# PSUM bank assignment of the attention-mix stage in a hand-synchronised GNN and layer-norm kernel, with the score stage's bank wait and the ScalarE view of the mix result

A Trainium2 kernel in raw Bass, reviewed for correctness before it was run.

## The reference

~~~python
import numpy as np
import jax
import jax.numpy as jnp
def _softmax(x, axis=-1):
    return jax.nn.softmax(x, axis=axis)
def _gelu(x):
    return jax.nn.gelu(x, approximate=True)
def _silu(x):
    return jax.nn.silu(x)
def _sigmoid(x):
    return jax.nn.sigmoid(x)
def _layernorm(x, axis=-1, eps=1e-05):
    m = jnp.mean(x, axis=axis, keepdims=True)
    v = jnp.var(x, axis=axis, keepdims=True)
    return (x - m) / jnp.sqrt(v + eps)
def _scatter_add(tgt, idx, src, axis=0):
    return tgt.at[idx].add(src)
def _segment_sum(src, seg, n):
    return jax.ops.segment_sum(src, seg, n)
kernel_name = 'mk_adj_resnorm_d1_adj_r2_e5d22d'
def setup_inputs(seed: int=0):
    np.random.seed(seed)
    _w = jnp.asarray
    def _rec_inputs():
        import jax
        import jax.numpy as jnp
        _gk = jax.random.key(seed)
        x = 0.0002141 + 1 * jax.random.normal(jax.random.fold_in(_gk, 1), (128, 64, 384), jnp.float32)
        _a = jax.random.bernoulli(jax.random.fold_in(_gk, 2), 0.125, (128, 64, 64))
        _a = jnp.logical_or(_a, jnp.swapaxes(_a, -1, -2))
        _a = jnp.logical_or(_a, jnp.eye(64, dtype=bool))
        adj = _a.astype(jnp.int32)
        return (x, adj)
    x, adj = _rec_inputs()
    def _L0_gnn_setup():
        import jax, jax.numpy as jnp
        import numpy as np
        B, S, HID, DEP, DS, NTYPES = (8, 128, 384, 64, 384, 45)
        NEG = -1000000000.0
        key = jax.random.key(seed)
        ks = jax.random.split(key, 10)
        sc = lambda fan_in: 1.0 / np.sqrt(fan_in)
        return {'h': jax.random.normal(ks[0], (B, S, HID), dtype=jnp.float32), 'dep_type_matrix': jax.random.randint(ks[1], (B, S, S), 0, NTYPES), 'dep_emb_table': jax.random.normal(ks[2], (NTYPES, DEP), dtype=jnp.float32), 'W1_w': jax.random.normal(ks[3], (HID + DEP, DS), dtype=jnp.float32) * sc(HID + DEP), 'W1_b': jnp.zeros((DS,), dtype=jnp.float32), 'W2_w': jax.random.normal(ks[4], (HID + DEP, DS), dtype=jnp.float32) * sc(HID + DEP), 'W2_b': jnp.zeros((DS,), dtype=jnp.float32), 'gcn_w': jax.random.normal(ks[5], (HID, HID), dtype=jnp.float32) * sc(HID), 'gcn_b': jnp.zeros((HID,), dtype=jnp.float32), 'Wo_w': jax.random.normal(ks[6], (DS, HID), dtype=jnp.float32) * sc(DS), 'Wo_b': jnp.zeros((HID,), dtype=jnp.float32)}
    _L0_gnn_all = _L0_gnn_setup()
    _L0_gnn_in = {k: v for k, v in _L0_gnn_all.items() if k in ('dep_emb_table', 'W1_w', 'W1_b', 'W2_w', 'W2_b', 'gcn_w', 'gcn_b', 'Wo_w', 'Wo_b')}
    del _L0_gnn_all
    return {'x': x, 'adj': adj, 'L0_gnn_dep_emb_table': _L0_gnn_in['dep_emb_table'], 'L0_gnn_W1_w': _L0_gnn_in['W1_w'], 'L0_gnn_W1_b': _L0_gnn_in['W1_b'], 'L0_gnn_W2_w': _L0_gnn_in['W2_w'], 'L0_gnn_W2_b': _L0_gnn_in['W2_b'], 'L0_gnn_gcn_w': _L0_gnn_in['gcn_w'], 'L0_gnn_gcn_b': _L0_gnn_in['gcn_b'], 'L0_gnn_Wo_w': _L0_gnn_in['Wo_w'], 'L0_gnn_Wo_b': _L0_gnn_in['Wo_b']}
def reference(x, adj, L0_gnn_dep_emb_table, L0_gnn_W1_w, L0_gnn_W1_b, L0_gnn_W2_w, L0_gnn_W2_b, L0_gnn_gcn_w, L0_gnn_gcn_b, L0_gnn_Wo_w, L0_gnn_Wo_b):
    import jax
    import jax.numpy as jnp
    def _L0_gnn_ref(h, dep_type_matrix, dep_emb_table, W1_w, W1_b, W2_w, W2_b, gcn_w, gcn_b, Wo_w, Wo_b):
        import jax, jax.numpy as jnp
        import numpy as np
        B, S, HID, DEP, DS, NTYPES = (8, 128, 384, 64, 384, 45)
        NEG = -1000000000.0
        adj = dep_type_matrix != 0
        dep_emb = dep_emb_table[dep_type_matrix]
        hi_t = jnp.einsum('bid,de->bie', h, W1_w[:HID])[:, :, None, :] + jnp.einsum('bijd,de->bije', dep_emb, W1_w[HID:]) + W1_b
        hj_t = jnp.einsum('bjd,de->bje', h, W2_w[:HID])[:, None, :, :] + jnp.einsum('bijd,de->bije', dep_emb, W2_w[HID:]) + W2_b
        relevance = jnp.sum(hi_t * hj_t, axis=-1)
        masked = jnp.where(adj, relevance, NEG)
        A = jax.nn.softmax(masked, axis=2)
        h_syn = h
        for _ in range(1):
            aggregated = jnp.einsum('bij,bjd->bid', A, h_syn)
            h_syn = jax.nn.relu(aggregated @ gcn_w + gcn_b)
        return h_syn @ Wo_w + Wo_b
    x = _layernorm(x + _L0_gnn_ref(x, adj, L0_gnn_dep_emb_table, L0_gnn_W1_w, L0_gnn_W1_b, L0_gnn_W2_w, L0_gnn_W2_b, L0_gnn_gcn_w, L0_gnn_gcn_b, L0_gnn_Wo_w, L0_gnn_Wo_b), axis=-1)
    return x
_drawn_inputs = setup_inputs
def setup_inputs(seed=0):
    import zlib
    import numpy as np
    out = dict(_drawn_inputs(seed))
    spreads = {'L0_gnn_W1_b': (0.0, 0.1),
     'L0_gnn_W2_b': (0.0, 0.1),
     'L0_gnn_gcn_b': (0.0, 0.1),
     'L0_gnn_Wo_b': (0.0, 0.1)}
    factors = {}
    for name, (base, spread) in spreads.items():
        noise = np.random.default_rng([zlib.crc32(name.encode()), seed]).standard_normal(out[name].shape)
        drawn = base * np.exp(spread * noise) if base else spread * noise
        out[name] = jnp.asarray(drawn.astype(out[name].dtype))
    for name, factor in factors.items():
        out[name] = (out[name] * factor).astype(out[name].dtype)
    return out
~~~

## The kernel before

This version failed with a data race:

~~~text
PsumBankConflict: PSUM bank conflict (core 0): PE WRITE(banks) and the earlier PE WRITE(banks) both use PSUM bank 5, partitions 0-31, and nothing orders them: the earlier instruction is PE instruction #175 and engine PE is only synchronized with PE instructions through #151. PSUM collision: two Tensor Engine matmuls from different row tiles (stationary operands at SBUF partitions 64 and 0, tiling mode 64x64) write the same PSUM bank quadrant (partitions 0-63 and 0-63) without ordering. The PE array runs different row tiles of one tiling mode concurrently; on trn2 this is NRT error 1004 (PSUM_COLLISION) at 4 or more fp32 columns per matmul and silently wrong sums at 1-2 columns. Order the two with a semaphore wait, or put them on different banks. (neuron-cc's scheduler fences such pairs, in a pass concourse does not run; Tile serializes the accesses to each PSUM bank.)
Prior Instruction I-439 :  PE Matmult out=[dt.float32@banks_set+3008:[[4096, 64], [1, 64]]] in=[dt.float32@at_sb_set+33216:[[512, 64], [1, 64]], dt.float32@hg_sb_set+198531:[[3080, 64], [1, 64]]] start_tensor_calc=True stop_tensor_calc=True tile_size=(64, 64) tile_position=(64, 0) 
Current Instruction I-457 :  PE Matmult out=[dt.float32@banks_set+2560:[[4096, 64], [1, 64]]] in=[dt.float32@at_sb_set:[[512, 64], [1, 64]], dt.float32@hg_sb_set+256:[[3080, 64], [1, 64]]] start_tensor_calc=True stop_tensor_calc=True tile_size=(64, 64) tile_position=(0, 0) 
~~~

Parts that the change does not touch are left out, as marked.

~~~python
from contextlib import ExitStack
import concourse.bass as bass
from concourse import mybir
F32 = mybir.dt.float32
F32R = mybir.dt.float32r
I32 = mybir.dt.int32
ALU = mybir.AluOpType
ACT = mybir.ActivationFunctionType
AX_X = mybir.AxisListType.X
AX_XY = mybir.AxisListType.XY
P = 128
NEG = 1.0e9
EPS = 1e-5
WARM_UP = 3
def gnn_layernorm_kernel(nc, x, x_t, adj, adj_t, edge, biases, w1_t, w2_t, gcn_w, wo_w, wo_b, out):
    HID, TOKENS = x_t.shape
    NODES = adj.shape[2]
    EDIM, NTYPES = edge.shape[0], edge.shape[1] - 2 * HID
    C = HID // P
    PAIRS = 4
    GT = PAIRS * P
    GROUPS = TOKENS // GT
    HALVES = PAIRS // 2
    HW = HID + 2
    MIX = PAIRS * NODES
    assert 2 * NODES == P and GROUPS % 2 == 0 and GROUPS >= 4
    x_rows = x.rearrange("b n d -> (b n) d").rearrange("(g q p) d -> g p q d", q=PAIRS, p=P)
    out_rows = out.rearrange("b n d -> (b n) d").rearrange("(g q p) d -> g p q d", q=PAIRS, p=P)
# ... lines 29 to 35 left out
    with ExitStack() as ctx:
        def sb(name, shape, dt=F32):
            return ctx.enter_context(nc.sbuf_tensor(name, shape, dt))
        def sem(name):
            return ctx.enter_context(nc.semaphore(name))
# ... lines 41 to 58 left out
        gcn_hi = sb("gcn_hi", [P, C, HW], F32R)
        gcn_lo = sb("gcn_lo", [P, C, HW], F32R)
        wo_hi = sb("wo_hi", [P, C, HID], F32R)
        wo_lo = sb("wo_lo", [P, C, HID], F32R)
        xt_sb = sb("xt_sb", [P, 2, C, GT])
        xt_hi = sb("xt_hi", [P, 2, C, GT], F32R)
        xt_lo = sb("xt_lo", [P, 2, C, GT], F32R)
        x_sb = sb("x_sb", [P, 2, PAIRS, HID])
        adj_sb = sb("adj_sb", [P, 2, PAIRS, NODES], I32)
        neg_sb = sb("neg_sb", [P, 2, PAIRS, NODES])
        gt_sb = sb("gt_sb", [P, C, GT])
        hg_sb = sb("hg_sb", [P, 2, PAIRS, HID + 1])
        srow = sb("srow", [P, PAIRS])
        rel = sb("rel", [P, PAIRS, NODES])
        nmax = sb("nmax", [P, PAIRS])
        prob = sb("prob", [P, PAIRS, NODES])
        psum_row = sb("psum_row", [P, PAIRS])
        rsum = sb("rsum", [P, PAIRS])
        attn = sb("attn", [P, PAIRS, P])
        at_sb = sb("at_sb", [P, GT])
        hs_sb = sb("hs_sb", [P, C, GT])
        hs_hi = sb("hs_hi", [P, C, GT], F32R)
        hs_lo = sb("hs_lo", [P, C, GT], F32R)
        y_sb = sb("y_sb", [P, 2, PAIRS, HID])
        stats = sb("stats", [P, PAIRS, 6])
        mv = sb("mv", [P, PAIRS, 2])
        veps = sb("veps", [P, PAIRS])
        mhalf = sb("mhalf", [P, PAIRS])
        eps_sb = sb("eps_sb", [P, PAIRS])
        rstd = sb("rstd", [P, PAIRS])
        nmr = sb("nmr", [P, PAIRS])
        adj_max = sb("adj_max", [P, PAIRS, NODES], I32)
        row_max = sb("row_max", [P, 1])
        all_max = sb("all_max", [1, 1])
        general = sb("general", [1, 1], I32)
        kinds = sb("kinds", [P, NTYPES], I32)
        ones = sb("ones", [P, 1])
        c1_all = sb("c1_all", [P, C, NTYPES])
        c2_all = sb("c2_all", [P, C, NTYPES])
        c12_all = sb("c12_all", [P, C, NTYPES])
        u_all = sb("u_all", [P, C, NTYPES])
        r_all = sb("r_all", [P, C, NTYPES])
        k_all = sb("k_all", [P, NTYPES])
        xu_sb = sb("xu_sb", [P, NTYPES])
        xr_sb = sb("xr_sb", [P, NTYPES])
        onehot = sb("onehot", [P, NODES, NTYPES])
        pick_u = sb("pick_u", [P, NODES])
        pick_r = sb("pick_r", [P, P])
        edges = sb("edges", [P, NODES])
        banks = ctx.enter_context(nc.psum_tensor("banks", [P, 8, 512], F32))
        bank = [banks[:, i, :] for i in range(8)]
        PROJ_BANK = bank[0:3]
        VALUE_BANK = [bank[0], bank[1], bank[3], bank[2]]
        OUT_BANK = bank[3:7]
        EVEN_BANK, LAST_BANK, ODD_BANK = 4, 5, 6
        score = bank[7]
        M_BANK = bank[4:7]
        C_BANK = bank[2], bank[7]
        edge_loaded = sem("edge_loaded")
        bias_loaded = sem("bias_loaded")
        w12_loaded = [sem(f"w12_loaded{c}") for c in range(C)]
        gcn_loaded = sem("gcn_loaded")
        wob_loaded = sem("wob_loaded")
        wo_loaded = sem("wo_loaded")
        xt0_loaded = sem("xt0_loaded")
        xt_loaded = [sem(f"xt_loaded{i}") for i in range(2)]
        x_loaded = [sem(f"x_loaded{i}") for i in range(2)]
        adj_loaded = [sem(f"adj_loaded{i}") for i in range(2)]
        stored = [sem(f"stored{i}") for i in range(2)]
        max_zero = sem("max_zero")
        adjmax = sem("adjmax")
        rowmax_ready = sem("rowmax_ready")
        rowmax_mm = sem("rowmax_mm")
        allmax_ready = sem("allmax_ready")
        general_ready = sem("general_ready")
        ident_zero = sem("ident_zero")
        ident_ready = sem("ident_ready")
        attn_zero = sem("attn_zero")
        c2_zero = sem("c2_zero")
        c2_mm = sem("c2_mm")
        c1_mm = sem("c1_mm")
        c2_ready = sem("c2_ready")
        c1_ready = sem("c1_ready")
        xt0_hi = sem("xt0_hi")
        xt0_lo = sem("xt0_lo")
        m_mm = sem("m_mm")
        m_hi_ready = sem("m_hi_ready")
        m_lo_ready = sem("m_lo_ready")
        rk_mm = sem("rk_mm")
        rk_ready = sem("rk_ready")
        gcn_hi_ready = sem("gcn_hi_ready")
        gcn_lo_ready = sem("gcn_lo_ready")
        wo_hi_ready = sem("wo_hi_ready")
        wo_lo_ready = sem("wo_lo_ready")
        xhi = sem("xhi")
        xlo = sem("xlo")
        negm = sem("negm")
        xb = sem("xb")
        proj_mm = sem("proj_mm")
        gt_ready = sem("gt_ready")
        score_mm = sem("score_mm")
        value_mm = sem("value_mm")
        hg_ready = sem("hg_ready")
        srow_ready = sem("srow_ready")
        masked = sem("masked")
        expd = sem("expd")
        normed = sem("normed")
        turn_mm = sem("turn_mm")
        at_ready = sem("at_ready")
        mix_begun = sem("mix_begun")
        mix_mm = sem("mix_mm")
        hsr = sem("hsr")
        hshi = sem("hshi")
        hslo = sem("hslo")
# ... lines 173 to 222 left out
        def half(g, slot):
            return g // 2 if isinstance(g, int) else (g - slot) // 2
        STORES = [HALVES * (GROUPS // 2), HALVES * (GROUPS // 2 - 1) + PAIRS]
        block = ctx.enter_context(nc.Block())
        @block.sync
        def _(sp):
# ... lines 229 to 249 left out
                for par in (1, 0):
                    g = 2 * i + 2 - par
                    sp.wait_ge(score_mm, g)
                    sp.wait_ge(xlo, g)
                    sp.dma_start(xt_sb[:, 1 - par], xt_cols[g + 1]).then_inc(xt_loaded[1 - par], 16)
                    sp.wait_ge(masked, 3 * g)
                    sp.wait_ge(adjmax, g)
                    sp.dma_start(adj_sb[:, 1 - par], adj_rows[g + 1]).then_inc(adj_loaded[1 - par], 16)
                    sp.wait_ge(added, PAIRS * g)
                    sp.dma_start(x_sb[:, 1 - par], x_rows[g + 1]).then_inc(x_loaded[1 - par], 16)
                    for h in range(HALVES):
                        store(g - 1, 1 - par, h)
            for h in range(HALVES):
                sp.wait_ge(y_end, h + 1)
                qs = slice(2 * h, 2 * h + 2)
                sp.dma_start(out_rows[GROUPS - 2][:, qs], y_sb[:, 0, qs]).then_inc(stored[0], 16)
            for q in range(PAIRS):
                if q < 2:
                    sp.wait_ge(y_end, HALVES + q + 1)
                else:
                    sp.wait_ge(y_ready, HALVES * (GROUPS - 2) + q - 1)
                sp.dma_start(out_rows[GROUPS - 1][:, q], y_sb[:, 1, q]).then_inc(stored[1], 16)
            again = is_general(sp)
            for slot in range(2):
                sp.wait_ge(stored[slot], 1 + 16 * STORES[slot])
            with sp.If(again):
                sp.sem_inc(pair_stored, 1)
                with sp.Fori(0, TOKENS // P) as n:
                    sp.wait_ge(pair_stored, 1 + 16 * n)
                    sp.dma_start(xt_sb[:, 0, :, 0:P], xt_pair[n]).then_inc(pair_xt_loaded, 16)
                    sp.dma_start(x_sb[:, 0, 0, :], x_pair[n]).then_inc(pair_x_loaded, 16)
                    sp.dma_start(adj_sb[:, 0, 0, :], adj_pair[n]).then_inc(pair_adj_loaded, 16)
                    sp.dma_start(adj_sb[:, 1, 0, :], adjt_pair[n]).then_inc(pair_adj_loaded, 16)
                    sp.wait_ge(pair_y_ready, n + 1)
                    sp.dma_start(out_pair[n], y_sb[:, 0, 0, :]).then_inc(pair_stored, 16)
                sp.wait_ge(pair_stored, 1 + 16 * (TOKENS // P))
        @block.tensor
        def _(pe):
            def three(acc, a_hi, a_lo, b_hi, b_lo, first, last):
                pe.matmul(acc, a_hi, b_hi, start=first, stop=False)
                pe.matmul(acc, a_hi, b_lo, start=False, stop=False)
                return pe.matmul(acc, a_lo, b_hi, start=False, stop=last)
            def proj(g, par):
                pe.wait_ge(xlo, g + 1)
                for f in range(C):
                    pe.wait_ge(hg_ready, PAIRS if isinstance(g, int) and g == 1 else PAIRS * g + min(f + 1, 2))
                    fs = slice(f * P, (f + 1) * P)
                    for c in range(C):
                        mm = three(PROJ_BANK[f][:, 0:GT], m_hi[:, c, fs], m_lo[:, c, fs],
                                   xt_hi[:, par, c, :], xt_lo[:, par, c, :], c == 0, c == C - 1)
                    mm.then_inc(proj_mm, 1)
            def score_stage(g, par):
                pe.wait_ge(gt_ready, C * (g + 1))
                if not (isinstance(g, int) and g == 0):
                    pe.wait_ge(at_ready, g)
                for q in range(PAIRS):
                    for c in range(C):
                        for h in range(2):
                            ts = slice(q * P + h * NODES, q * P + (h + 1) * NODES)
                            mm = pe.matmul(score[h * NODES:(h + 1) * NODES, ts], gt_sb[:, c, ts],
                                           xt_sb[:, par, c, ts], start=(c == 0), stop=(c == C - 1))
                mm.then_inc(score_mm, 1)
            def value(g, par, q):
                if isinstance(g, int) and g == 0 and q < 2:
                    pe.wait_ge(xt0_lo, 1)
                else:
                    pe.wait_ge(xlo, g + 1)
                if q < 2:
                    if isinstance(g, int) and g == 1:
                        pe.wait_ge(gt_ready, C + q + 1)
                    elif not isinstance(g, int) or g > 0:
                        pe.wait_ge(gt_ready, C * (g - 1) + q + 1)
                elif q == 2 and isinstance(g, int) and g == 1:
                    pe.wait_ge(hg_ready, 3)
                elif q == 3:
                    pe.wait_ge(gt_ready, C * (g + 1))
                ts = slice(q * P, (q + 1) * P)
                for c in range(C):
                    mm = three(VALUE_BANK[q][:, 0:HW], xt_hi[:, par, c, ts], xt_lo[:, par, c, ts],
                               gcn_hi[:, c, :], gcn_lo[:, c, :], c == 0, c == C - 1)
                mm.then_inc(value_mm, 1)
            def turn(g):
                pe.wait_ge(normed, 2 * (g + 1))
                for q in range(PAIRS):
                    mm = pe.transpose(score[:, q * P:(q + 1) * P], attn[:, q, :], ident[:])
                mm.then_inc(turn_mm, 1)
            def mix(g, par):
                pe.wait_ge(at_ready, g + 1)
                pe.wait_ge(hg_ready, PAIRS * (g + 1))
                def pass_of(*streams):
                    for q in range(PAIRS):
                        for f, h, b, at in streams:
                            rows = slice(h * NODES, (h + 1) * NODES)
                            for e in range(2):
                                mm = pe.matmul(
                                    bank[b][e * NODES:(e + 1) * NODES, at + q * NODES:at + (q + 1) * NODES],
                                    hg_sb[rows, par, q, f * P + e * NODES:f * P + (e + 1) * NODES],
                                    at_sb[rows, q * P + h * NODES:q * P + (h + 1) * NODES], start=True, stop=True)
                    return mm
                if not (isinstance(g, int) and g == 0):
                    pe.wait_ge(added, PAIRS * (g - 1) + 3)
                pe.sem_inc(mix_begun, 1)
                pass_of((0, 0, EVEN_BANK, 0), (2, 1, LAST_BANK, MIX))
                if not (isinstance(g, int) and g == 0):
                    pe.wait_ge(added, PAIRS * g)
                    pe.sem_inc(mix_begun, 1)
                pass_of((1, 0, EVEN_BANK, MIX), (0, 1, ODD_BANK, 0))
                pass_of((2, 0, LAST_BANK, 0), (1, 1, ODD_BANK, MIX)).then_inc(mix_mm, 1)
            def out_chunk(g, q, c):
                if c == 0:
                    if q > 0:
                        pe.wait_ge(hsr, C * g + q)
                    elif not (isinstance(g, int) and g == GROUPS - 1):
                        pe.wait_ge(hg_ready, PAIRS * (g + 1) + 3)
                ts = slice(q * P, (q + 1) * P)
                acc = OUT_BANK[q][:, 0:HID]
                pe.wait_ge(hshi, C * g + c + 1)
                pe.matmul(acc, hs_hi[:, c, ts], wo_hi[:, c, :], start=(c == 0), stop=False)
                pe.matmul(acc, hs_hi[:, c, ts], wo_lo[:, c, :], start=False, stop=False)
                if c == 1:
                    pe.wait_ge(hslo1, g + 1)
                else:
                    pe.wait_ge(hslo, 2 * g + (1 if c == 0 else 2))
                mm = pe.matmul(acc, hs_lo[:, c, ts], wo_hi[:, c, :], start=False, stop=(c == C - 1))
                if c == C - 1:
                    mm.then_inc(out_mm, 1)
            def c_stage(n, w, done):
                for c in range(C):
                    mm = pe.matmul(C_BANK[n][:, c:c + 1], w[:, c * P:(c + 1) * P], emb_sb[:, 1:2],
                                   start=True, stop=True)
                mm.then_inc(done, 1)
            pe.wait_ge(attn_zero, 1)
            for _ in range(WARM_UP):
                pe.matmul(OUT_BANK[0][:, 0:HID], attn[:, 0, :], attn[:, 0:C, :].rearrange("p q n -> p (q n)"),
                          start=True, stop=True)
            pe.wait_ge(c2_zero, 1)
            for c in range(C):
                pe.wait_ge(w12_loaded[c], 32)
                for d in range(C):
                    mm = pe.matmul(M_BANK[d][:, 0:HID + 1], w1t_sb[:, c, d * P:(d + 1) * P], w2t_sb[:, c, :],
                                   start=(c == 0), stop=(c == C - 1))
                    if c == 0 and d == 0:
                        pe.wait_ge(edge_loaded, 16)
                        c_stage(1, w2e_sb, c2_mm)
                    if c == C - 1:
                        mm.then_inc(m_mm, 1)
                if c == 0:
                    pe.wait_ge(c2_ready, 1)
                    for d in range(C):
                        pe.matmul(M_BANK[d][:, HID:HID + 1], w1t_sb[:, 0, d * P:(d + 1) * P],
                                  c2_sb[:, 0:1], start=False, stop=False)
            c_stage(0, w1e_sb, c1_mm)
            pe.wait_ge(gcn_lo_ready, 1 + C)
            value(0, 0, 0)
            pe.wait_ge(c1_ready, 1)
            for d in range(C):
                for c in range(C):
                    pe.matmul(score[:, d:d + 1], w2t_sb[:, c, d * P:(d + 1) * P], c1_sb[:, c:c + 1],
                              start=(c == 0), stop=(c == C - 1))
            value(0, 0, 1)
            for c in range(C):
                mm = pe.matmul(score[:, C:C + 1], c1_sb[:, c:c + 1].to_broadcast([P, P]),
# ... lines 412 to 417 left out
            def body(g, par, first, last):
                score_stage(g, par)
                if first:
                    proj(1, 1)
                    pe.wait_ge(ident_ready, 1)
                    pe.wait_ge(wo_lo_ready, 1)
                else:
                    for q in range(PAIRS):
                        for c in range(C):
# ... lines 427 to 448 left out
            pe.wait_ge(rowmax_ready, 1)
            pe.wait_ge(at_ready, GROUPS)
            pe.transpose(score[0:1, 0:P], row_max[:], ident[:]).then_inc(rowmax_mm, 1)
            with pe.If(is_general(pe)):
                for slot in range(2):
                    pe.wait_ge(stored[slot], 1 + 16 * STORES[slot])
                for n, w in enumerate((w1e_sb, w2e_sb)):
                    for c in range(C):
                        mm = pe.matmul(bank[n][:, c * NTYPES:(c + 1) * NTYPES], w[:, c * P:(c + 1) * P], emb_sb,
                                       start=True, stop=True)
                mm.then_inc(c_all_mm, 1)
                pe.wait_ge(c_all_ready, 1)
                pe.wait_ge(c12_ready, 1)
                for n, (w, c_all) in enumerate(((w1t_sb, c2_all), (w2t_sb, c1_all))):
                    for f in range(C):
                        for c in range(C):
                            pe.matmul(bank[2 + n][:, f * NTYPES:(f + 1) * NTYPES], w[:, c, f * P:(f + 1) * P],
                                      c_all[:, c, :], start=(c == 0), stop=(c == C - 1))
                for c in range(C):
                    mm = pe.matmul(bank[4][:, 0:NTYPES], ones[:].to_broadcast([P, P]), c12_all[:, c, :],
                                   start=(c == 0), stop=(c == C - 1))
                mm.then_inc(tables_mm, 1)
                pe.wait_ge(tables_ready, 1)
                with pe.Fori(0, TOKENS // P) as n:
                    pe.wait_ge(pair_xt_loaded, 16 * (n + 1))
                    for f in range(C):
                        for c in range(C):
                            for part in (m_hi, m_lo):
                                pe.matmul(bank[0][:, f * P:(f + 1) * P], f32(part[:, c, f * P:(f + 1) * P]),
                                          xt_sb[:, 0, c, 0:P], start=(c == 0 and part is m_hi),
                                          stop=(c == C - 1 and part is m_lo))
                    for acc, table in ((bank[1][:, 0:HID], gcn_sb), (bank[2][:, 0:NTYPES], u_all),
                                       (bank[3][:, 0:NTYPES], r_all)):
                        for c in range(C):
                            mm = pe.matmul(acc, xt_sb[:, 0, c, 0:P], table[:, c, :],
                                           start=(c == 0), stop=(c == C - 1))
                    mm.then_inc(pair_x_mm, 1)
                    pe.wait_ge(pair_x_ready, n + 1)
                    for c in range(C):
                        pe.matmul(score[:, 0:P], gt_sb[:, c, 0:P], xt_sb[:, 0, c, 0:P], start=(c == 0), stop=False)
                    pe.wait_ge(pair_pick, 6 * n + 3)
                    pe.matmul(score[:, 0:P], pick_r[:], ident[:], start=False, stop=True).then_inc(pair_score_mm, 1)
                    pe.wait_ge(pair_attn, n + 1)
                    pe.transpose(score[:, P:2 * P], attn[:, 0, :], ident[:]).then_inc(pair_turn_mm, 1)
                    pe.wait_ge(pair_at_ready, n + 1)
                    for f in range(C):
                        mm = pe.matmul(bank[4][:, f * P:(f + 1) * P], hg_sb[:, 0, 0, f * P:(f + 1) * P],
                                       at_sb[:, 0:P], start=True, stop=True)
                    mm.then_inc(pair_mix_mm, 1)
                    pe.wait_ge(pair_hs_ready, n + 1)
                    for c in range(C):
                        mm = pe.matmul(bank[5][:, 0:HID], hs_sb[:, c, 0:P], wo_sb[:, c, :],
                                       start=(c == 0), stop=(c == C - 1))
                    mm.then_inc(pair_out_mm, 1)
        @block.scalar
        def _(act):
            act.dma_start(bias_sb[:], biases).then_inc(bias_loaded, 16)
            def split_x(g, slot):
                act.wait_ge(xt_loaded[slot], 16 * (half(g, slot) + 1))
                act.copy(xt_hi[:, slot], xt_sb[:, slot]).then_inc(xhi, 1)
            def project_out(g, chunks=range(C)):
                for f in chunks:
                    act.wait_ge(proj_mm, C * g + f + 1)
                    act.activation(gt_sb[:, f, :], PROJ_BANK[f][:, 0:GT], ACT.Identity,
                                   bias=r_sb[:, f:f + 1]).then_inc(gt_ready, 1)
            def mixed(f):
                if f == 2:
                    halves = banks[:, LAST_BANK, :].rearrange("p (h m) -> p h m", h=2)
                else:
                    halves = banks[:, EVEN_BANK:ODD_BANK + 1:ODD_BANK - EVEN_BANK, f * MIX:(f + 1) * MIX]
                return halves.rearrange("p h (q n) -> p h q n", n=NODES)
            def normalise(g, slot, part, pairs):
                act.wait_ge(nmr_ready, part + 1)
                for q in pairs:
                    a = act.activation(y_sb[:, slot, q, :], y_sb[:, slot, q, :], ACT.Identity,
                                       bias=nmr[:, q:q + 1], scale=rstd[:, q:q + 1])
                a.then_inc(y_end, 1)
            act.wait_ge(xt0_loaded, 16)
            act.copy(xt_hi[:, 0, :, 0:GT // 2], xt_sb[:, 0, :, 0:GT // 2]).then_inc(xt0_hi, 1)
            act.wait_ge(gcn_loaded, 16)
            act.copy(gcn_hi[:, :, 0:HID], gcn_sb[:]).then_inc(gcn_hi_ready, 1)
            act.wait_ge(xt_loaded[0], 16)
            act.copy(xt_hi[:, 0, :, GT // 2:GT], xt_sb[:, 0, :, GT // 2:GT]).then_inc(xhi, 1)
            for d in range(C):
                act.wait_ge(m_mm, d + 1)
                act.copy(gcn_hi[:, d, HID:HW],
                         M_BANK[d][:, HID:HID + 1].to_broadcast([P, 2])).then_inc(gcn_hi_ready, 1)
            for d in range(C):
                act.wait_ge(gcn_lo_ready, d + 2)
                act.copy(m_hi[:, d, :], M_BANK[d][:, 0:HID]).then_inc(m_hi_ready, 1)
            split_x(1, 1)
            act.wait_ge(wo_loaded, 16)
            act.copy(wo_hi[:], wo_sb[:]).then_inc(wo_hi_ready, 1)
            act.wait_ge(rk_ready, 1)
            act.wait_ge(bias_loaded, 16)
            project_out(0)
            def body(g, par, first, last):
                if not first and not last:
                    split_x(g + 1, 1 - par)
                if first:
                    project_out(1, (0,))
                act.wait_ge(masked, 3 * (g + 1))
                for q in range(PAIRS):
                    a = act.activation(prob[:, q, :], rel[:, q, :], ACT.Exp, bias=nmax[:, q:q + 1],
                                       accum_out=psum_row[:, q:q + 1])
                a.then_inc(expd, 1)
                if first:
                    project_out(1, (1, 2))
                act.wait_ge(turn_mm, g + 1)
                act.copy(at_sb[:], score[:, 0:GT]).then_inc(at_ready, 1)
                act.wait_ge(mix_mm, g + 1)
                for f in range(C):
                    act.activation(hs_sb[:, f, :].rearrange("p (q h n) -> p h q n", h=2, n=NODES), mixed(f),
                                   ACT.Relu, bias=gb_sb[:, f:f + 1]).then_inc(hsr, 1)
                if last:
                    normalise(g - 1, 0, 0, (0, 1))
                    normalise(g - 1, 0, 1, (2, 3))
                elif not first:
                    project_out(g + 1)
            run(act, body)
            for q in (0, 1):
                normalise(GROUPS - 1, 1, HALVES + q, (q,))
            with act.If(is_general(act)):
                with act.Fori(0, TOKENS // P) as n:
# ... lines 573 to 578 left out
                    for f in range(C):
                        a = act.activation(hs_sb[:, f, 0:P], bank[4][:, f * P:(f + 1) * P], ACT.Relu,
                                           bias=gb_sb[:, f:f + 1])
                    a.then_inc(pair_hs_ready, 1)
        @block.vector
        def _(dve):
# ... lines 585 to 616 left out
            dve.tensor_tensor(w2t_sb[:, 1:C, HID], C_BANK[1][:, 1:C], b2_sb[:, 1:C], ALU.add).then_inc(c2_ready, 1)
            halves = [slice(0, GT // 2), slice(GT // 2, GT)]
            dve.wait_ge(xt0_hi, 1)
            dve.tensor_tensor(xt_lo[:, 0, :, halves[0]], xt_sb[:, 0, :, halves[0]], f32(xt_hi[:, 0, :, halves[0]]),
                              ALU.subtract).then_inc(xt0_lo, 1)
            dve.wait_ge(gcn_hi_ready, 1)
# ... lines 623 to 630 left out
            dve.wait_ge(xhi, 1)
            dve.tensor_tensor(xt_lo[:, 0, :, halves[1]], xt_sb[:, 0, :, halves[1]], f32(xt_hi[:, 0, :, halves[1]]),
                              ALU.subtract).then_inc(xlo, 1)
            for d in range(C):
# ... lines 635 to 646 left out
            def body(g, par, first, last):
# ... lines 648 to 654 left out
                for q in range(PAIRS):
                    for h in range(2):
                        ps = slice(h * NODES, (h + 1) * NODES)
                        a = dve.scalar_tensor_tensor(
                            rel[ps, q, :], score[ps, q * P + h * NODES:q * P + (h + 1) * NODES],
                            srow[ps, q:q + 1], adj_sb[ps, par, q, :], ALU.add, ALU.mult)
                a.then_inc(masked, 1)
# ... lines 662 to 667 left out
                if first:
                    dve.wait_ge(max_zero, 1)
                else:
                    dve.wait_ge(adjmax, g)
                dve.tensor_tensor(adj_max[:], adj_max[:], adj_sb[:, par], ALU.max).then_inc(adjmax, 1)
# ... lines 673 to 677 left out
                for h in range(2):
                    ps = slice(h * NODES, (h + 1) * NODES)
                    a = dve.tensor_tensor(attn[ps, :, h * NODES:(h + 1) * NODES], prob[ps],
                                          rsum[ps, :].rearrange("p (q o) -> p q o", o=1)
                                          .to_broadcast([NODES, PAIRS, NODES]), ALU.mult)
                a.then_inc(normed, 1)
                if not first:
# ... lines 685 to 692 left out
                elif not last:
# ... lines 694 to 697 left out
                    normalise(g - 1, 1 - par, 2, (2, 3))
                else:
                    moments((2, 3))
                for f in range(C):
                    dve.wait_ge(hsr, C * g + f + 1)
                    dve.tensor_copy(hs_hi[:, f, :], hs_sb[:, f, :]).then_inc(hshi, 1)
                    if (f != 1) if last else (f == 1):
                        dve.wait_ge(hshi, C * g + f + 1)
                        dve.tensor_tensor(hs_lo[:, f, :], hs_sb[:, f, :], f32(hs_hi[:, f, :]),
                                          ALU.subtract).then_inc(hslo if last else hslo1, 1)
                if first:
                    value_out(1, 1, 1)
# ... lines 710 to 733 left out
            with dve.If(is_general(dve)):
# ... lines 735 to 737 left out
                for n, (c_all, b_sb) in enumerate(((c1_all, b1_sb), (c2_all, b2_sb))):
                    for c in range(C):
                        a = dve.tensor_scalar(c_all[:, c, :], bank[n][:, c * NTYPES:(c + 1) * NTYPES],
                                              b_sb[:, c:c + 1], None, ALU.add)
                a.then_inc(c_all_ready, 1)
# ... lines 743 to 745 left out
                for c in range(C):
                    dve.tensor_copy(u_all[:, c, :], bank[2][:, c * NTYPES:(c + 1) * NTYPES])
                    dve.tensor_copy(r_all[:, c, :], bank[3][:, c * NTYPES:(c + 1) * NTYPES])
                dve.tensor_copy(k_all[:], bank[4][:, 0:NTYPES]).then_inc(tables_ready, 1)
                dve.wait_ge(tables_ready, 1)
                dve.wait_ge(zero_ready, 1)
                dve.wait_ge(kinds_ready, 1)
                def spread(row):
                    return row.rearrange("p (o t) -> p o t", o=1).to_broadcast([P, NODES, NTYPES])
                with dve.Fori(0, TOKENS // P) as n:
                    dve.wait_ge(pair_x_mm, n + 1)
                    for c in range(C):
                        dve.tensor_copy(gt_sb[:, c, 0:P], bank[0][:, c * P:(c + 1) * P])
                    dve.tensor_copy(hg_sb[:, 0, 0, 0:HID], bank[1][:, 0:HID])
                    dve.tensor_copy(xr_sb[:], bank[3][:, 0:NTYPES])
                    dve.tensor_tensor(xu_sb[:], bank[2][:, 0:NTYPES], k_all[:], ALU.add).then_inc(pair_x_ready, 1)
                    dve.wait_ge(pair_adj_loaded, 32 * (n + 1))
                    for side, row in ((1, xr_sb), (0, xu_sb)):
                        done = 6 * n + (0 if side else 3)
                        if not side:
                            dve.wait_ge(pair_pick, done)
                        dve.tensor_tensor(onehot[:], adj_sb[:, side, 0, :].rearrange("p (m o) -> p m o", o=1)
                                          .to_broadcast([P, NODES, NTYPES]), spread(kinds[:]),
                                          ALU.is_equal).then_inc(pair_pick, 1)
                        dve.wait_ge(pair_x_ready, n + 1)
# ... lines 771 to 773 left out
                        if side:
                            for h in range(2):
                                ps = slice(h * NODES, (h + 1) * NODES)
                                a = dve.tensor_reduce(pick_r[ps, ps], onehot[ps], AX_X, ALU.add)
                        else:
                            a = dve.tensor_reduce(pick_u[:], onehot[:], AX_X, ALU.add)
                        a.then_inc(pair_pick, 1)
                    dve.wait_ge(pair_score_mm, n + 1)
                    dve.wait_ge(pair_pick, 6 * (n + 1))
                    for h in range(2):
                        ps = slice(h * NODES, (h + 1) * NODES)
                        a = dve.tensor_tensor(rel[ps, 0, :], score[ps, ps], pick_u[ps], ALU.add)
                    a.then_inc(pair_rel, 1)
# ... lines 787 to 797 left out
                    for h in range(2):
                        ps = slice(h * NODES, (h + 1) * NODES)
                        a = dve.tensor_tensor(attn[ps, 0, ps], prob[ps, 0, :],
                                              rsum[ps, 0:1].to_broadcast([NODES, NODES]), ALU.mult)
                    a.then_inc(pair_attn, 1)
                    dve.wait_ge(pair_out_mm, n + 1)
                    dve.wait_ge(pair_x_loaded, 16 * (n + 1))
                    dve.tensor_tensor(y_sb[:, 0, 0, :], bank[5][:, 0:HID], x_sb[:, 0, 0, :],
                                      ALU.add).then_inc(pair_y, 1)
                    dve.wait_ge(pair_y, 3 * n + 1)
# ... lines 808 to 817 left out
        def _(pool):
# ... lines 819 to 857 left out
            def body(g, par, first, last):
# ... lines 859 to 866 left out
                if not last:
                    bias_x(g + 1, 1 - par)
                for f in ((1,) if last else (0, 2)):
                    pool.wait_ge(hshi, C * g + f + 1)
                    pool.tensor_tensor(hs_lo[:, f, :], hs_sb[:, f, :], f32(hs_hi[:, f, :]),
                                       ALU.subtract).then_inc(hslo1 if last else hslo, 1)
            run(pool, body)
            pool.wait_ge(y_end, HALVES)
# ... lines 875 to 884 left out
def kernel(x, adj, L0_gnn_dep_emb_table, L0_gnn_W1_w, L0_gnn_W1_b, L0_gnn_W2_w, L0_gnn_W2_b,
# ... lines 886 to 909 left out
    for name, a in laid_out.items():
        a = np.ascontiguousarray(a)
        arrays[f"in_{name}_dram"] = a
        args.append(nc.dram_tensor(f"in_{name}_dram", a.shape, mybir.dt.from_np(a.dtype), kind="ExternalInput").ap())
    out = nc.dram_tensor("out_0_dram", x.shape, F32, kind="ExternalOutput").ap()
# ... lines 915 to 918 left out
~~~

## The change

The mix stage runs 64x64 tiled matmuls whose two row tiles may execute at the same time, so the two graphs of a pair must not write the same PSUM bank quadrant without ordering. The change gives graph half 0 banks 4 and 5 and graph half 1 banks 6 and 7, with bank 7 borrowed from the score stage once the attention has been copied out. ScalarE then reads each feature chunk from two banks that lie two apart. The next score stage waits for the ReLU of the previous group, because bank 7 now also holds mix output.

~~~diff
--- before.py
+++ after.py
@@ -109,9 +109,9 @@
         bank = [banks[:, i, :] for i in range(8)]
         PROJ_BANK = bank[0:3]
         VALUE_BANK = [bank[0], bank[1], bank[3], bank[2]]
         OUT_BANK = bank[3:7]
-        EVEN_BANK, LAST_BANK, ODD_BANK = 4, 5, 6
+        MIX_BANK = ((4, 4, 5), (6, 6, 7))
         score = bank[7]
         M_BANK = bank[4:7]
         C_BANK = bank[2], bank[7]
         edge_loaded = sem("edge_loaded")
@@ -300,9 +300,9 @@
                     mm.then_inc(proj_mm, 1)
             def score_stage(g, par):
                 pe.wait_ge(gt_ready, C * (g + 1))
                 if not (isinstance(g, int) and g == 0):
-                    pe.wait_ge(at_ready, g)
+                    pe.wait_ge(hsr, C * g)
                 for q in range(PAIRS):
                     for c in range(C):
                         for h in range(2):
                             ts = slice(q * P + h * NODES, q * P + (h + 1) * NODES)
@@ -337,25 +337,26 @@
                 pe.wait_ge(at_ready, g + 1)
                 pe.wait_ge(hg_ready, PAIRS * (g + 1))
                 def pass_of(*streams):
                     for q in range(PAIRS):
-                        for f, h, b, at in streams:
+                        for f, h in streams:
+                            at = MIX * (f % 2)
                             rows = slice(h * NODES, (h + 1) * NODES)
                             for e in range(2):
                                 mm = pe.matmul(
-                                    bank[b][e * NODES:(e + 1) * NODES, at + q * NODES:at + (q + 1) * NODES],
+                                    bank[MIX_BANK[h][f]][e * NODES:(e + 1) * NODES, at + q * NODES:at + (q + 1) * NODES],
                                     hg_sb[rows, par, q, f * P + e * NODES:f * P + (e + 1) * NODES],
                                     at_sb[rows, q * P + h * NODES:q * P + (h + 1) * NODES], start=True, stop=True)
                     return mm
                 if not (isinstance(g, int) and g == 0):
                     pe.wait_ge(added, PAIRS * (g - 1) + 3)
                 pe.sem_inc(mix_begun, 1)
-                pass_of((0, 0, EVEN_BANK, 0), (2, 1, LAST_BANK, MIX))
+                pass_of((0, 0), (2, 1))
                 if not (isinstance(g, int) and g == 0):
                     pe.wait_ge(added, PAIRS * g)
                     pe.sem_inc(mix_begun, 1)
-                pass_of((1, 0, EVEN_BANK, MIX), (0, 1, ODD_BANK, 0))
-                pass_of((2, 0, LAST_BANK, 0), (1, 1, ODD_BANK, MIX)).then_inc(mix_mm, 1)
+                pass_of((1, 0), (0, 1))
+                pass_of((2, 0), (1, 1)).then_inc(mix_mm, 1)
             def out_chunk(g, q, c):
                 if c == 0:
                     if q > 0:
                         pe.wait_ge(hsr, C * g + q)
@@ -511,12 +512,10 @@
                     act.wait_ge(proj_mm, C * g + f + 1)
                     act.activation(gt_sb[:, f, :], PROJ_BANK[f][:, 0:GT], ACT.Identity,
                                    bias=r_sb[:, f:f + 1]).then_inc(gt_ready, 1)
             def mixed(f):
-                if f == 2:
-                    halves = banks[:, LAST_BANK, :].rearrange("p (h m) -> p h m", h=2)
-                else:
-                    halves = banks[:, EVEN_BANK:ODD_BANK + 1:ODD_BANK - EVEN_BANK, f * MIX:(f + 1) * MIX]
+                at, b = MIX * (f % 2), MIX_BANK[0][f]
+                halves = banks[:, b:b + 3:2, at:at + MIX]
                 return halves.rearrange("p h (q n) -> p h q n", n=NODES)
             def normalise(g, slot, part, pairs):
                 act.wait_ge(nmr_ready, part + 1)
                 for q in pairs:
~~~

## The check

The check is the build for the chip, then a run in the instruction-level simulator with its race detector on. The run must end, and the outputs must be finite and agree with the reference within bounds. The ways it can end:

A. it passes
B. a data race: two accesses to the same memory (SBUF, PSUM or DRAM) that nothing orders, a PSUM bank conflict among them
C. a semaphore race: a wait that different increments can meet, or an increment or clear that is not ordered with a wait and can change what the wait sees
D. deadlock or hang: instructions wait on each other for ever, whether the build finds the cycle, the simulator stops, or the run times out
E. NaN or inf turns up in an output or on the way
F. wrong values: finite, but they differ from the reference by more than the check allows
G. a read of memory that was never written or still holds another tile's data, or an access out of bounds
H. the build refuses the kernel: no space, an operand or instruction that the hardware rules do not allow, or a check of the builder such as low-precision accumulation
I. the chip stops the program with an error

## The review, before the run

**Row-tile collision inside `mix`.** With `MIX_BANK = ((4, 4, 5), (6, 6, 7))`, h=0 (row tile 0) writes only banks 4 and 5. h=1 (row tile 64) writes only banks 6 and 7. The passes pair 4 with 7, 4 with 6, and 5 with 6. No bank is written from both row tiles, even where one pass runs into the next. The reported collision is gone, in line with the Trainium skill's page on PSUM about row tiles and banks.

**Columns and view.** `at = MIX * (f % 2)` gives 0, 256, 0, each 256 wide, so chunks 0 and 1 fill banks 4 and 6 without overlap. `banks[:, b:b + 3:2, at:at + MIX]` yields banks 4,6 / 4,6 / 5,7. The slice 5:8:2 stays inside eight banks. The h, q, n order matches the `hs_sb` rearrange. Safe.

**Bank 7 before the mix.** DVE's score read precedes `masked`, then `normed`, then `turn`. ACT's `at_sb` copy precedes `pe.wait_ge(at_ready, g + 1)`. Safe.

**Bank 7 after the mix.** `pe.wait_ge(hsr, C * g)` covers all three ReLU reads of group g-1, including f=2. From g=2 it is already implied, because `project_out` follows the ReLUs on ACT. For g=1 it is needed and present. It adds no cycle: `hsr` needs only `mix_mm`, and mix(g-1) precedes `score_stage(g)` on PE. The final `row_max` transpose into bank 7 waits for `rowmax_ready` and `at_ready`. The last group's output chunks come first in PE order and wait for `hshi` up to C*g+3, which follows the f=2 ReLU.

**Banks 4 to 6 before the mix.** `OUT_BANK` is banks 3 to 6. `added` of PAIRS*(g-1)+3 frees banks 3, 4 and 5, and PAIRS*g frees bank 6 before pass 2 writes it. Safe.

**Banks 4 to 6 after the mix.** This is the place that deserves the least trust. `out_chunk` takes its bank after `pe.wait_ge(hsr, C * g + q)`. That count fits one chunk per bank, with chunk q-1 in bank 3+q. The present layout needs more:
- q=1 writes bank 4, read by ReLU f=0 and f=1. It needs C*g+2 and gets C*g+1.
- q=2 writes bank 5, read by f=2. It needs C*g+3 and gets C*g+2.
- q=3 writes bank 6, read by f=0 and f=1. It needs C*g+2 and gets C*g+3, which is enough.

Inside `body` the loop is q outside c. There `out_chunk(g-1, 0, 2)` has already waited for `hshi` at all three chunks, and `score_stage` for all of `hsr`, so nothing is exposed.

The last group's chunks are not preceded by another score stage, and their loop is not shown. Three things point to c outside q there. The function is cut per chunk. The last group's hi/lo split is divided differently between DVE and Pool. The per-q `hsr` waits are redundant in any q-outer order.

In a c-outer order, `out_chunk(last, 1, 0)` holds only `hsr` C*g+1, `hshi` C*g+1 and the first `hslo`. DVE issued both of the latter after waiting for `hsr` C*g+1 alone. Nothing then orders the PE write of bank 4 columns 0:384 after ACT's f=1 read of bank 4 columns 256:512. In real time the ReLU probably ends first, but a detector that follows wait thresholds reports a PSUM bank conflict. The skill's PSUM page says a PE write and a ScalarE read in one bank and quadrant collide even at disjoint columns.

If the tail is q-outer, or waits for every ReLU first, the version passes.

**Rest.** `hsr` has one producer and counts C per group. Dtypes and arithmetic are unchanged. Every column that ACT reads is written by a mix matmul with `start=True`.

Chances: A 36, B 52, C 2, D 4, E 1, F 2, G 1, H 1, I 1.
Forecast: B.

## The result

The version failed with a data race.

~~~text
PsumBankConflict: PSUM bank conflict (core 0): PE WRITE(banks) and the earlier Activation READ(banks) both use PSUM bank 4, partitions 0-31, and nothing orders them: the earlier instruction is Activation instruction #201 and engine PE is only synchronized with Activation instructions through #200. Two engines may not access one 2048-byte PSUM bank within the same 32-partition quadrant at the same time, reads included and whether or not their bytes overlap (here partitions 0-127 on Activation and 0-127 on PE): the bank is one single-ported RAM per partition and the hardware does not arbitrate. On trn2 the NEFF runs to completion and NRT reports TRAINIUM_NC_ERROR_TYPE_PSUM_COLLISION (NRT_EXEC_COMPLETED_WITH_ERR, code 1004), a colliding read can return corrupted data and a colliding Activation or DVE write is mostly dropped; measured for every pairing of a PE write, an Activation read or write and a DVE read or write in one block, clean across quadrants and across banks. Order the two with a semaphore wait, or put them on different banks. (neuron-cc's scheduler fences such pairs, in a pass concourse does not run; Tile serializes the accesses to each PSUM bank.)
Prior Instruction I-1484 : ACT Activation out=[dt.float32@hs_sb_set+512:[[1536, 128], [64, 2], [128, 4], [1, 64]]] in=[dt.float32@banks_set+2304:[[4096, 128], [1024, 2], [1, 256]], dt.float32@bias_sb_set+7:[[9, 128], [1, 1]], 1, 0] func=ActivationFunctionType.Relu  update:S[hsr]++1
Current Instruction I-1189 :  PE Matmult wait:S[hshi]>=46 out=[dt.float32@banks_set+2048:[[4096, 128], [1, 384]]] in=[dt.float32r@wo_hi_set:[[1152, 128], [1, 384]], dt.float32r@hs_hi_set+128:[[1536, 128], [1, 128]]] start_tensor_calc=True stop_tensor_calc=False tile_size=(128, 128) tile_position=(0, 0) 
~~~

## The repair

A later version passed the same check. Against the failing version:

~~~diff
--- before.py
+++ after.py
@@ -353,19 +353,19 @@
                 pass_of((0, 0), (2, 1))
                 if not (isinstance(g, int) and g == 0):
                     pe.wait_ge(added, PAIRS * g)
                     pe.sem_inc(mix_begun, 1)
                 pass_of((1, 0), (0, 1))
                 pass_of((2, 0), (1, 1)).then_inc(mix_mm, 1)
             def out_chunk(g, q, c):
                 if c == 0:
                     if q > 0:
-                        pe.wait_ge(hsr, C * g + q)
+                        pe.wait_ge(hsr, C * g + (0, 2, 3, 2)[q])
                     elif not (isinstance(g, int) and g == GROUPS - 1):
                         pe.wait_ge(hg_ready, PAIRS * (g + 1) + 3)
                 ts = slice(q * P, (q + 1) * P)
                 acc = OUT_BANK[q][:, 0:HID]
                 pe.wait_ge(hshi, C * g + c + 1)
                 pe.matmul(acc, hs_hi[:, c, ts], wo_hi[:, c, :], start=(c == 0), stop=False)
                 pe.matmul(acc, hs_hi[:, c, ts], wo_lo[:, c, :], start=False, stop=False)
                 if c == 1:
                     pe.wait_ge(hslo1, g + 1)
~~~

## Why

The fault is a wait in `out_chunk` that counts too few ReLUs: `pe.wait_ge(hsr, C * g + q)`. It lets chunk q start once q feature chunks of the mix result have been read. The bank layout needs a different count.

The message decodes as follows.
- `OUT_BANK = bank[3:7]`, so `banks_set+2048` (4 × 512) is bank 4, the output bank of q=1. The operand `hs_hi_set+128` is c=0, q=1.
- The wait `hshi >= 46` equals `C * g + c + 1` with C=3 and c=0, so g=15. With 8192 tokens in groups of 512 there are 16 groups, so this is the last one. The PE instruction is the first matmul of `out_chunk(15, 1, 0)`, writing columns 0:384 of bank 4.
- The ACT read starts at `banks_set+2304`, which is bank 4 column 256, and its other half lies 1024 elements on, in bank 6. Its output `hs_sb_set+512` is f=1. It is the second ReLU of a group.

`MIX_BANK = ((4, 4, 5), (6, 6, 7))` puts f=0 and f=1 both in bank 4, so q=1 needs two ReLUs done, hsr ≥ 47. The code waits for 45+1 = 46. `hshi >= 46` adds nothing, because DVE makes that increment after `dve.wait_ge(hsr, C * g + f + 1)` with f=0. This fits PE being synchronized through ACT #200 (the f=0 ReLU) and not #201 (f=1). PE's write and ACT's read of columns 256:512 are therefore unordered.

The fault needs an order in which `out_chunk(15, 1, 0)` comes before any c=1 chunk of that group. A chunk with c=1 waits for `hshi` 47, which lies behind the f=1 ReLU. The loop that calls it is left out, but the message requires this order. For the other groups, `score_stage(g)` now waits `hsr >= C * g`, which covers all three ReLUs of group g-1. If the left-out loop in `body` calls `out_chunk(g-1, q, c)`, those groups are covered.

The change did not create the mismatch. With `EVEN_BANK = 4`, f=0 and f=1 already shared bank 4, and `out_chunk` had the same count. The old version stopped at the row-tile collision in `mix` before reaching the tail. That the old layout would also have failed here is arithmetic, not run.

The repair changes one line to `pe.wait_ge(hsr, C * g + (0, 2, 3, 2)[q])`:
- q=1, bank 4: waits for f=0 and f=1 (47). This entry removes the reported pair.
- q=2, bank 5: read by f=2, so it needs three (48) and previously waited for two. By the same arithmetic it would be the next fault if the left-out loop issues `out_chunk(15, 2, 0)` before any c=2 chunk. No run shows it failing alone.
- q=3, bank 6: read by f=0 and f=1, so two suffice. The old count of three was already safe, and this entry cures nothing.
- The 0 for q=0 is never used, since that branch runs only for `q > 0`.

This is a cure. The ReLU raises `hsr` on completion, and PE now waits for every ReLU read of the bank it overwrites. It adds no cycle: these ReLUs need only `mix_mm`, which PE raises before the group's output chunks. The repaired version passed. The evidence does not settle whether the two instructions would overlap in real time.

## On a chip

It can do harm: the Trainium skill's PSUM page says a PE write and a ScalarE read in one bank and quadrant collide, with status 1004 and mostly wrong read data. By the code PE also overwrites columns 256:384, which the f=1 ReLU reads, so a late ReLU would take output sums for mix results. Whether they overlap depends on timing no run shows, since DVE's split and earlier matmuls may give the ReLU time to finish.

## The review in hindsight

The forecast was right, and so was its cause. The deciding step was the table of needed against waited counts per output bank: "q=1 writes bank 4, read by ReLU f=0 and f=1. It needs C*g+2 and gets C*g+1." It then separated the body from the tail, showed that `hshi` and `hslo` for c=0 carry only the f=0 ReLU, and named bank 4, the f=1 read and the last group, as the tool later did. It inferred the c-outer tail from redundant waits and the per-chunk function, and said that the loop was not shown.

One omission is small. Its citation of collisions "even at disjoint columns" is right, but it did not say that its own ranges, 0:384 and 256:512, overlap in 256:384. Besides the bank collision, PE can overwrite data the ReLU has yet to read. It also did not remark that the old layout shared bank 4 between f=0 and f=1, so the mismatch predates the change.

## What to carry to other kernels

When a change concerns which PSUM banks a stage fills, recount every wait that guards the next writer of each bank, including waits in functions the diff does not touch. For each bank, list all instructions that read it and check that the threshold reaches the last of them, not the one whose index matches the writer's. Check the tail separately from the steady loop, because waits that cover a weak count in the loop may be absent there. When a run stops at its first conflict, later conflicts in the same code have not been ruled out.
